# Moving the gathered rows out of the decay buffer, storing C straight from the scattered rows, and reordering work across the Pool, ScalarE, VectorE and TensorE queues

A Trainium2 kernel in raw Bass, reviewed for correctness before it was run.

## The reference

~~~python
import numpy as np
import jax
import jax.numpy as jnp
def _softmax(x, axis=-1):
    return jax.nn.softmax(x, axis=axis)
def _gelu(x):
    return jax.nn.gelu(x, approximate=True)
def _silu(x):
    return jax.nn.silu(x)
def _sigmoid(x):
    return jax.nn.sigmoid(x)
def _layernorm(x, axis=-1, eps=1e-05):
    m = jnp.mean(x, axis=axis, keepdims=True)
    v = jnp.var(x, axis=axis, keepdims=True)
    return (x - m) / jnp.sqrt(v + eps)
def _scatter_add(tgt, idx, src, axis=0):
    return tgt.at[idx].add(src)
def _segment_sum(src, seg, n):
    return jax.ops.segment_sum(src, seg, n)
kernel_name = 'mk_conv_preact_d2_conv_nchw1024_r4_456f6f'
def setup_inputs(seed: int=0):
    np.random.seed(seed)
    _w = jnp.asarray
    def _rec_inputs():
        import jax
        import jax.numpy as jnp
        _gk = jax.random.key(seed)
        x = -7.109e-05 + 0.9999 * jax.random.normal(jax.random.fold_in(_gk, 1), (16, 256, 32, 32), jnp.float32)
        return x
    x = _rec_inputs()
    def _L0_conv_setup():
        import jax, jax.numpy as jnp
        import numpy as np
        key = jax.random.key(seed)
        ks = jax.random.split(key, 7)
        B, C, H, W = (16, 256, 32, 32)
        E, R = (8, 16)
        return {'x': jax.random.normal(ks[0], (B, C, H, W), dtype=jnp.float32), 'W1': jax.random.normal(ks[1], (E, R, C), dtype=jnp.float32) * 0.03, 'b1': jax.random.normal(ks[2], (E, R), dtype=jnp.float32) * 0.01, 'W2': jax.random.normal(ks[3], (E, C, R), dtype=jnp.float32) * 0.03, 'b2': jax.random.normal(ks[4], (E, C), dtype=jnp.float32) * 0.01, 'Wg': jax.random.normal(ks[5], (E, C), dtype=jnp.float32) * 0.03, 'bg': jax.random.normal(ks[6], (E,), dtype=jnp.float32) * 0.01}
    _L0_conv_all = _L0_conv_setup()
    _L0_conv_in = {k: v for k, v in _L0_conv_all.items() if k in ('W1', 'b1', 'W2', 'b2', 'Wg', 'bg')}
    del _L0_conv_all
    def _L1_conv_setup():
        import jax, jax.numpy as jnp
        import numpy as np
        from jax import lax
        C1 = 256
        C2 = 256
        D_STATE = 8
        HEADS = 2
        D_INNER = 256
        D_HEAD = D_INNER // HEADS
        def _mobius_perm(mobius, H, W):
            ys, xs = jnp.meshgrid(jnp.linspace(-1.0, 1.0, H), jnp.linspace(-1.0, 1.0, W), indexing='ij')
            z = (xs + 1j * ys).reshape(-1).astype(jnp.complex64)
            perms = []
            for h in range(mobius.shape[0]):
                a, b, c, d = (mobius[h, 0], mobius[h, 1], mobius[h, 2], mobius[h, 3])
                s = jnp.sqrt(jnp.clip(jnp.abs(a * d - b * c), 0.001))
                a, b, c, d = (a / s, b / s, c / s, d / s)
                w = (a * z + b) / (c * z + d + 1e-06)
                score = jnp.real(w) + 1.3 * jnp.imag(w)
                perms.append(jnp.argsort(score))
            return jnp.stack(perms, 0)
        def _gather_last(v, idx):
            return jnp.take_along_axis(v, jnp.broadcast_to(idx, v.shape[:-1] + (idx.shape[-1],)), axis=-1)
        def _selective_scan(x, dt, A, Bt, Ct, D):
            Bsz, Hh, Dh, N = x.shape
            S = A.shape[-1]
            dA = jnp.exp(dt[:, :, None, :] * A[None, :, :, None])
            dB = dt[:, :, None, :] * Bt
            def step(h, inp):
                dA_t, dB_t, x_t, C_t = inp
                h = dA_t[:, :, None, :] * h + dB_t[:, :, None, :] * x_t[..., None]
                y_t = jnp.einsum('bhds,bhs->bhd', h, C_t)
                return (h, y_t)
            h0 = jnp.zeros((Bsz, Hh, Dh, S), x.dtype)
            inputs = (jnp.moveaxis(dA, -1, 0), jnp.moveaxis(dB, -1, 0), jnp.moveaxis(x, -1, 0), jnp.moveaxis(Ct, -1, 0))
            _, ys = lax.scan(step, h0, inputs)
            return jnp.moveaxis(ys, 0, -1) + D[None, :, None, None] * x
        key = jax.random.key(seed)
        ks = jax.random.split(key, 8)
        S = D_STATE
        x = jax.random.normal(ks[0], (8, C1, 32, 32), jnp.float32)
        in_proj_w = jax.random.normal(ks[1], (3 * D_INNER, C1), jnp.float32) / np.sqrt(C1)
        in_proj_b = jnp.zeros((3 * D_INNER,), jnp.float32)
        dw_w = jax.random.normal(ks[2], (D_INNER, 1, 3), jnp.float32) / np.sqrt(3.0)
        dw_b = jnp.zeros((D_INNER,), jnp.float32)
        dbc_w = jax.random.normal(ks[3], (HEADS * (1 + 2 * S), D_INNER), jnp.float32) / np.sqrt(D_INNER)
        dbc_b = jnp.zeros((HEADS * (1 + 2 * S),), jnp.float32)
        A_log = jnp.log(jnp.tile(jnp.arange(1, S + 1, dtype=jnp.float32), (HEADS, 1)))
        Dparam = jnp.ones((HEADS,), jnp.float32)
        mobius = jnp.tile(jnp.array([[1.0, 0.0, 0.0, 1.0]], jnp.float32), (HEADS, 1)) + 0.05 * jax.random.normal(ks[4], (HEADS, 4), jnp.float32)
        out_proj_w = jax.random.normal(ks[5], (C2, D_INNER), jnp.float32) / np.sqrt(D_INNER)
        out_proj_b = jnp.zeros((C2,), jnp.float32)
        return dict(x=x, in_proj_w=in_proj_w, in_proj_b=in_proj_b, dw_w=dw_w, dw_b=dw_b, dbc_w=dbc_w, dbc_b=dbc_b, A_log=A_log, Dparam=Dparam, mobius=mobius, out_proj_w=out_proj_w, out_proj_b=out_proj_b)
    _L1_conv_all = _L1_conv_setup()
    _L1_conv_in = {k: v for k, v in _L1_conv_all.items() if k in ('in_proj_w', 'in_proj_b', 'dw_w', 'dw_b', 'dbc_w', 'dbc_b', 'A_log', 'Dparam', 'mobius', 'out_proj_w', 'out_proj_b')}
    del _L1_conv_all
    return {'x': x, 'L0_conv_W1': _L0_conv_in['W1'], 'L0_conv_b1': _L0_conv_in['b1'], 'L0_conv_W2': _L0_conv_in['W2'], 'L0_conv_b2': _L0_conv_in['b2'], 'L0_conv_Wg': _L0_conv_in['Wg'], 'L0_conv_bg': _L0_conv_in['bg'], 'L1_conv_in_proj_w': _L1_conv_in['in_proj_w'], 'L1_conv_in_proj_b': _L1_conv_in['in_proj_b'], 'L1_conv_dw_w': _L1_conv_in['dw_w'], 'L1_conv_dw_b': _L1_conv_in['dw_b'], 'L1_conv_dbc_w': _L1_conv_in['dbc_w'], 'L1_conv_dbc_b': _L1_conv_in['dbc_b'], 'L1_conv_A_log': _L1_conv_in['A_log'], 'L1_conv_Dparam': _L1_conv_in['Dparam'], 'L1_conv_mobius': _L1_conv_in['mobius'], 'L1_conv_out_proj_w': _L1_conv_in['out_proj_w'], 'L1_conv_out_proj_b': _L1_conv_in['out_proj_b']}
def reference(x, L0_conv_W1, L0_conv_b1, L0_conv_W2, L0_conv_b2, L0_conv_Wg, L0_conv_bg, L1_conv_in_proj_w, L1_conv_in_proj_b, L1_conv_dw_w, L1_conv_dw_b, L1_conv_dbc_w, L1_conv_dbc_b, L1_conv_A_log, L1_conv_Dparam, L1_conv_mobius, L1_conv_out_proj_w, L1_conv_out_proj_b):
    import jax
    import jax.numpy as jnp
    def _L0_conv_ref(x, W1, b1, W2, b2, Wg, bg):
        import jax, jax.numpy as jnp
        import numpy as np
        y = jnp.mean(x, axis=(2, 3))
        gate = jax.nn.softmax(y @ Wg.T + bg, axis=1)
        h = jax.nn.relu(jnp.einsum('bc,erc->ber', y, W1) + b1)
        s = jnp.einsum('ber,ecr->bec', h, W2) + b2
        scale = jax.nn.sigmoid(jnp.einsum('bec,be->bc', s, gate))
        return x * scale[:, :, None, None]
    def _L1_conv_ref(x, in_proj_w, in_proj_b, dw_w, dw_b, dbc_w, dbc_b, A_log, Dparam, mobius, out_proj_w, out_proj_b):
        import jax, jax.numpy as jnp
        import numpy as np
        from jax import lax
        C1 = 256
        C2 = 256
        D_STATE = 8
        HEADS = 2
        D_INNER = 256
        D_HEAD = D_INNER // HEADS
        def _mobius_perm(mobius, H, W):
            ys, xs = jnp.meshgrid(jnp.linspace(-1.0, 1.0, H), jnp.linspace(-1.0, 1.0, W), indexing='ij')
            z = (xs + 1j * ys).reshape(-1).astype(jnp.complex64)
            perms = []
            for h in range(mobius.shape[0]):
                a, b, c, d = (mobius[h, 0], mobius[h, 1], mobius[h, 2], mobius[h, 3])
                s = jnp.sqrt(jnp.clip(jnp.abs(a * d - b * c), 0.001))
                a, b, c, d = (a / s, b / s, c / s, d / s)
                w = (a * z + b) / (c * z + d + 1e-06)
                score = jnp.real(w) + 1.3 * jnp.imag(w)
                perms.append(jnp.argsort(score))
            return jnp.stack(perms, 0)
        def _gather_last(v, idx):
            return jnp.take_along_axis(v, jnp.broadcast_to(idx, v.shape[:-1] + (idx.shape[-1],)), axis=-1)
        def _selective_scan(x, dt, A, Bt, Ct, D):
            Bsz, Hh, Dh, N = x.shape
            S = A.shape[-1]
            dA = jnp.exp(dt[:, :, None, :] * A[None, :, :, None])
            dB = dt[:, :, None, :] * Bt
            def step(h, inp):
                dA_t, dB_t, x_t, C_t = inp
                h = dA_t[:, :, None, :] * h + dB_t[:, :, None, :] * x_t[..., None]
                y_t = jnp.einsum('bhds,bhs->bhd', h, C_t)
                return (h, y_t)
            h0 = jnp.zeros((Bsz, Hh, Dh, S), x.dtype)
            inputs = (jnp.moveaxis(dA, -1, 0), jnp.moveaxis(dB, -1, 0), jnp.moveaxis(x, -1, 0), jnp.moveaxis(Ct, -1, 0))
            _, ys = lax.scan(step, h0, inputs)
            return jnp.moveaxis(ys, 0, -1) + D[None, :, None, None] * x
        Bsz, _, H, W = x.shape
        N = H * W
        heads, S = A_log.shape
        d_inner = dw_w.shape[0]
        d_head = d_inner // heads
        xz = jax.nn.silu(jnp.einsum('oc,bchw->bohw', in_proj_w, x) + in_proj_b[None, :, None, None])
        x_ssm, res, gate = jnp.split(xz, 3, axis=1)
        xf = x_ssm.reshape(Bsz, d_inner, N)
        xf = lax.conv_general_dilated(xf, dw_w, (1,), [(1, 1)], dimension_numbers=('NCH', 'OIH', 'NCH'), feature_group_count=d_inner) + dw_b[None, :, None]
        xf = jax.nn.silu(xf)
        x_h = xf.reshape(Bsz, heads, d_head, N)
        perm = _mobius_perm(mobius, H, W)
        x_h = _gather_last(x_h, perm[None, :, None, :])
        dbc = (jnp.einsum('oc,bcn->bon', dbc_w, xf) + dbc_b[None, :, None]).reshape(Bsz, heads, 1 + 2 * S, N)
        dt = jax.nn.softplus(dbc[:, :, 0])
        B_t = dbc[:, :, 1:1 + S]
        C_t = dbc[:, :, 1 + S:]
        dt = _gather_last(dt, perm[None, :, :])
        B_t = _gather_last(B_t, perm[None, :, None, :])
        C_t = _gather_last(C_t, perm[None, :, None, :])
        A = -jnp.exp(A_log)
        y_h = _selective_scan(x_h, dt, A, B_t, C_t, Dparam)
        inv = jnp.argsort(perm, axis=-1)
        y_h = _gather_last(y_h, inv[None, :, None, :])
        y = y_h.reshape(Bsz, d_inner, H, W)
        y = y * jax.nn.silu(gate) + res
        return jax.nn.silu(jnp.einsum('oc,bchw->bohw', out_proj_w, y) + out_proj_b[None, :, None, None])
    def _gn(v, G=32, eps=1e-05):
        B_, C_, H_, W_ = v.shape
        g = v.reshape(B_, G, C_ // G, H_, W_)
        m = jnp.mean(g, axis=(2, 3, 4), keepdims=True)
        s = jnp.var(g, axis=(2, 3, 4), keepdims=True)
        return ((g - m) / jnp.sqrt(s + eps)).reshape(v.shape)
    def _ln_c(v, eps=1e-06):
        m = jnp.mean(v, axis=1, keepdims=True)
        s = jnp.var(v, axis=1, keepdims=True)
        return (v - m) / jnp.sqrt(s + eps)
    def _ln_t(v, eps=1e-05):
        m = jnp.mean(v, axis=-1, keepdims=True)
        s = jnp.var(v, axis=-1, keepdims=True)
        return (v - m) / jnp.sqrt(s + eps)
    def _to_tokens(v):
        B_, C_, H_, W_ = v.shape
        return v.reshape(B_, C_, H_ * W_).transpose(0, 2, 1)
    def _from_tokens(t, like):
        B_, C_, H_, W_ = like.shape
        return t.transpose(0, 2, 1).reshape(B_, C_, H_, W_)
    x = x + _L0_conv_ref(_gn(x), L0_conv_W1, L0_conv_b1, L0_conv_W2, L0_conv_b2, L0_conv_Wg, L0_conv_bg)
    x = x + _L1_conv_ref(_gn(x), L1_conv_in_proj_w, L1_conv_in_proj_b, L1_conv_dw_w, L1_conv_dw_b, L1_conv_dbc_w, L1_conv_dbc_b, L1_conv_A_log, L1_conv_Dparam, L1_conv_mobius, L1_conv_out_proj_w, L1_conv_out_proj_b)
    return x
_drawn_inputs = setup_inputs
def setup_inputs(seed=0):
    import zlib
    import numpy as np
    out = dict(_drawn_inputs(seed))
    spreads = {'L1_conv_in_proj_b': (0.0, 0.311),
     'L1_conv_dw_b': (0.0, 0.8),
     'L1_conv_dbc_b': (0.0, 0.8),
     'L1_conv_Dparam': (1.0, 0.6),
     'L1_conv_out_proj_b': (0.0, 0.1)}
    factors = {'L0_conv_W1': 64.0,
     'L0_conv_b1': 64.0,
     'L0_conv_W2': 64.0,
     'L0_conv_b2': 64.0,
     'L0_conv_Wg': 64.0,
     'L0_conv_bg': 64.0,
     'L1_conv_A_log': 8.0,
     'L1_conv_mobius': 8.0}
    for name, (base, spread) in spreads.items():
        noise = np.random.default_rng([zlib.crc32(name.encode()), seed]).standard_normal(out[name].shape)
        drawn = base * np.exp(spread * noise) if base else spread * noise
        out[name] = jnp.asarray(drawn.astype(out[name].dtype))
    for name, factor in factors.items():
        out[name] = (out[name] * factor).astype(out[name].dtype)
    return out
~~~

## The kernel before

This version passed the check below.

Parts that the change does not touch are left out, as marked.

~~~python
import numpy as np
from contextlib import ExitStack
import concourse.bass as bass
from concourse import mybir
F32 = mybir.dt.float32
U32 = mybir.dt.uint32
ALU = mybir.AluOpType
ACT = mybir.ActivationFunctionType
AX = mybir.AxisListType
P = 128
B, C, IMG = 16, 256, 32
N = IMG * IMG
CT = C // P
H, S = 2, 8
E, R = 8, 16
NB = 2
PH = B // NB
NT = N // P
L = 16
CPT = P // L
NC = N // L
K1 = 1 + 2 * S
ROW = NB * (P + K1)
Q = NB * NT
HALF = 512
EPS = 1e-5
SEG, CUM, TOT = 0, Q * L, Q * L + Q
EEW = TOT + Q * CPT
CONST_WIDTHS = dict(ident=P, after=P, upto=P, ones=P, group=P, before=P, notbefore=P,
                    fromstart=L, chunk=CPT, causal=P, diag=L, gridcol=2 * NT)
CONST_AT = {}
# ... lines 32 to 35 left out
CONST_W = _at
PRM_P, PRM_A, PRM_B, PRM_BIAS, PRM_W = 0, 2, 4, 6, 12
# ... lines 38 to 50 left out
def build(nc, x_d, w1g_d, b1g_d, w2_d, b2_d, inw_d, inb_d, dww_d, dwb_d, dbcw_d, dbcb_d, alog_d,
          dpar_d, mob_d, outw_d, outb_d, const_d, out_d):
    with ExitStack() as ctx:
        def sb(name, width, dt=F32):
            return ctx.enter_context(nc.sbuf_tensor(name, [P, width], dt))
        def sem(name):
            return ctx.enter_context(nc.semaphore(name))
        def v(tensor, off, *dims, parts=P, p0=0):
            width = tensor.shape[1]
            assert off + sum(step * (count - 1) for step, count in dims) < width
            return bass.AP(tensor, p0 * width + off, [[width, parts]] + [list(d) for d in dims])
        xt_d = nc.dram_tensor("xt_scratch", [H * N, ROW], F32)
        yt_d = nc.dram_tensor("yt_scratch", [H * N, NB * P], F32)
        cd_d = nc.dram_tensor("cd_scratch", [H * N, S * NB], F32)
        CH = 4
# ... lines 66 to 93 left out
        W_OFF = S * EEW
        A_SUM, A_SQ = 400, 400 + B
        INB, DWW, DWB, OUTB, DBCB, ANEG, DPAR, MOB = 0, 6, 12, 14, 16, 50, 66, 68
        pj = [ctx.enter_context(nc.psum_tensor(f"pj{i}", [P, HALF], F32)) for i in range(4)]
        tp = [ctx.enter_context(nc.psum_tensor(f"tp{i}", [P, HALF], F32)) for i in range(2)]
        sg = ctx.enter_context(nc.psum_tensor("sg", [P, HALF], F32))
        st = ctx.enter_context(nc.psum_tensor("st", [P, HALF], F32))
        def const(name, *dims, off=0, parts=P):
            width = CONST_WIDTHS[name]
            return v(cst, CONST_AT[name] + off, *(dims or ((1, width),)), parts=parts)
# ... lines 104 to 156 left out
        A_U, R_U, G_U, E_U, O_U = NB * 4, H * NB * 2, NB * 4, NB * 4, NB * 4
        X_U, T_U, Y_U = NB * NT, H * NB * NT // 2, NB * H * 2
        AHEAD = 2
        def wait(eng, semaphore, value):
            if isinstance(value, int) and value <= 0:
                return
            eng.wait_ge(semaphore, value)
        def first(i):
            return isinstance(i, int) and i == 0
        def last_phase(i):
# ... lines 167 to 181 left out
        def _(sp):
# ... lines 183 to 188 left out
            sp.dma_start(cst[:, :], const_d).then_inc(grid_in, 16)
            sp.dma_start(v(small, MOB, (1, 8)), bcast(mob_d, 8)).then_inc(grid_in, 16)
            for b in range(NB):
                load_x(0, 0, b)
            sp.dma_start(v(small, ANEG, (1, 16)), bcast(alog_d, 16)).then_inc(weights_in, 16)
            sp.dma_start(v(small, DPAR, (1, 2)), bcast(dpar_d, 2)).then_inc(weights_in, 16)
            sp.dma_start(v(small, DBCB, (1, H * K1)), bcast(dbcb_d, H * K1)).then_inc(weights_in, 16)
            sp.dma_start(v(small, INB, (1, 6)), inb_d).then_inc(weights_in, 16)
            sp.dma_start(v(small, DWW, (1, 6)), dww_d).then_inc(weights_in, 16)
            sp.dma_start(v(small, DWB, (1, 2)), dwb_d).then_inc(weights_in, 16)
            sp.dma_start(v(small, OUTB, (1, 2)), outb_d).then_inc(weights_in, 16)
            for b in range(NB):
                load_x(1, 1, b)
            sp.dma_start(v(inw, 0, (3 * C, CT), (1, 3 * C)), inw_d).then_inc(weights_in, 16)
            sp.dma_start(v(outw, 0, (C, CT), (1, C)), outw_d).then_inc(weights_in, 16)
            sp.dma_start(v(dbcw, 0, (H * K1, CT), (1, H * K1)), dbcw_d).then_inc(weights_in, 16)
            sp.dma_start(v(xp, 0, (136, CT), (1, 136)), w1g_d).then_inc(weights_in, 16)
            sp.dma_start(v(xp, 272, (1, 136), parts=1), b1g_d).then_inc(weights_in, 16)
            sp.dma_start(v(xp, 408, (1, C)), w2_d).then_inc(weights_in, 16)
            sp.dma_start(v(xp, 664, (1, C), parts=E), b2_d).then_inc(weights_in, 16)
            for i in range(2, PH + 2):
                sp.wait_ge(stats_done, i - 1)
                sp.wait_ge(stats_done_a, i - 1)
                for b in range(NB):
                    load_x(i % PH, i % 2, b)
            def load_rows(i):
                sp.wait_ge(rows_scattered, 256 * (i + 1))
                if first(i):
                    sp.wait_ge(params_ready, 1)
                else:
                    sp.wait_ge(ch_used, T_U * i)
                for off, width, loaded in ((NB * P, NB * K1, dbc_rows_in), (0, NB * P, x_rows_in)):
                    sp.dma_start(v(xp, off, (ROW, H * NT), (1, width)),
                                 bass.AP(xt_d, off, [[ROW, P], [P * ROW, H * NT], [1, width]])).then_inc(loaded, 16)
            def store_c(i):
                sp.wait_ge(dbc_rows_in, 16 * (i + 1))
                sp.dma_start(bass.AP(cd_d, 0, [[S * NB, P], [P * S * NB, H * NT], [1, S * NB]]),
                             v(xp, NB * (P + 1 + S), (ROW, H * NT), (1, S * NB))).then_inc(c_stored, 16)
            def load_c(i):
                sp.wait_ge(c_stored, 16 * (i + 1))
                run = L * S * NB
                for h in range(H):
                    for c in range(CPT):
                        sp.dma_start(v(crow, h * NT * run, (run, NT), (1, run), parts=L, p0=c * L),
                                     bass.AP(cd_d, (h * NT * CPT + c) * run, [[0, L], [CPT * run, NT], [1, run]])).then_inc(crow_in[h], 16)
            def store_out(i, par, b):
                sp.wait_ge(out_ready, (i * NB + b + 1) * CT)
                at = i * NB + b
                dst = out_dram[:, at:at + 1] if isinstance(at, int) else out_dram[:, bass.ds(at, 1)]
                sp.dma_start(dst, v(xb[par], b * CT * N, (CT * N, 1), (N, CT), (1, N))).then_inc(out_stored[par][b], 16)
            def cycle(i, par, half, more):
                for h in range(H):
                    sp.wait_ge(r_drained, i * R_U + (h + 1) * 4)
                    sp.dma_start(bass.AP(yt_d, h * N * NB * P, [[NB * P, P], [P * NB * P, NT], [1, NB * P]]),
                                 v(rs, h * NT * NB * P, (NB * P, NT), (1, NB * P))).then_inc(y_stored[h], 16)
                if not last_phase(i):
                    load_rows(i + 1)
                    store_c(i + 1)
                store_out(i, par, 0)
                if not last_phase(i):
                    load_c(i + 1)
                store_out(i, par, 1)
                if more:
                    for b in range(NB):
                        sp.wait_ge(out_stored[par][b], 16 * (half + 1))
                        load_x(i + 2, par, b)
            load_rows(0)
            store_c(0)
            load_c(0)
            cycle(0, 0, 0, True)
            with sp.Fori(0, (PH - 4) // 2) as t:
                cycle(t * 2 + 1, 1, t, True)
                cycle(t * 2 + 2, 0, t + 1, True)
            for i in range(PH - 3, PH):
                cycle(i, i % 2, i // 2, i < PH - 2)
            for par in range(2):
                for b in range(NB):
                    sp.wait_ge(out_stored[par][b], 16 * (PH // 2))
        @block.gpsimd
        def _(pool):
            pool.wait_ge(params_ready, 1)
            def hold(semaphore, value):
                if isinstance(value, int) and value <= 0:
                    return
# ... lines 273 to 284 left out
            def weights_gate(i, par, b):
                hold(a_full, i * A_U + (b + 1) * 4)
                scaled(par, b, 0, 2 * C, wg_ready)
            def weights_residual(i, par):
                hold(e_full, i * E_U)
                for b in range(NB):
                    scaled(par, b, 1, C, wr_ready)
            def scatter(i, tiles):
                for nt in tiles:
                    hold(stage_ready, i * NT + nt + 1)
                    if nt == 0:
                        hold(dbc_rows_in, 16 * i)
                        hold(x_rows_in, 16 * i)
                    for h in range(H):
                        k = h * NT + nt
                        pool.indirect_dma_start(
                            out=xt_d.ap(), out_offset=bass.IndirectOffsetOnAxis(ap=idx[:, k:k + 1], axis=0),
                            in_=v(stage, (nt * H + h) * ROW, (1, ROW)), in_offset=None).then_inc(rows_scattered, 16)
            def gather(i, h):
                hold(y_stored[h], 16 * (i + 1))
                if h == 0:
                    hold(mblk_ready, H * (i + 1))
                    hold(hs_ready, H * NB * S * (i + 1))
                for nt in range(NT):
                    k = h * NT + nt
                    pool.indirect_dma_start(
                        out=v(big, k * NB * P, (1, NB * P)), out_offset=None, in_=yt_d.ap()[0:(h + 1) * N],
                        in_offset=bass.IndirectOffsetOnAxis(ap=idx[:, k:k + 1], axis=0)).then_inc(y_gathered[h], 16)
            def weigh(i, h):
                hold(ee_ready, i * H + h + 1)
                hold(crow_in[h], 16 * CPT * (i + 1))
                hold(m_step, (i * H + h) * 3)
                for s in range(S):
                    for b in range(NB):
                        last = nc.gpsimd.tensor_tensor(
                            v(big, W_OFF + (s * Q + b * NT) * L, (L, NT), (1, L)),
                            v(big, s * EEW + SEG + b * NT * L, (L, NT), (1, L)),
                            v(crow, h * NT * L * S * NB + s * NB + b, (L * S * NB, NT), (S * NB, L)), ALU.mult)
                last.then_inc(w_ready, 1)
            def first_tap(i, b):
                for ot in range(CT):
                    hold(a_drained, i * A_U + b * 4 + ot * 2 + 2)
                    hold(x_full, (i * NB + b) * NT)
                    nc.gpsimd.tensor_scalar(v(xf, ot * N, (1, N)), v(xs, ot * (N + 2), (1, N)), v(small, DWW + ot * 3, (1, 1)), 0.0,
                                            ALU.mult, ALU.add).then_inc(conv_step[ot], 1)
            def cycle(i, par, half):
                more = not last_phase(i)
                weigh(i, 0)
                if more:
                    if not first(i):
                        hold(pcur_ready, i + 2)
                        weights_x(i + 1, 1 - par, 0)
                    weights_x(i + 1, 1 - par, 1)
                weights_residual(i, par)
                weigh(i, 1)
                if more:
                    weights_gate(i + 1, 1 - par, 0)
                    weights_gate(i + 1, 1 - par, 1)
                    first_tap(i + 1, 1)
                gather(i, 0)
                if more:
                    scatter(i + 1, range(0, 2))
                gather(i, 1)
                if more:
                    scatter(i + 1, range(2, NT))
            hold(pcur_ready, 1)
            for b in range(NB):
                weights_x(0, 0, b)
            for b in range(NB):
                weights_gate(0, 0, b)
            first_tap(0, 1)
            hold(ranks_ready, 1)
            scatter(0, range(NT))
            hold(pcur_ready, 2)
            weights_x(1, 1, 0)
            phases(pool, cycle)
        @block.scalar
        def _(act):
            def did(ins):
                ins.then_inc(setup_a, 1)
            act.wait_ge(setup_v, V_MOB)
            did(nc.scalar.activation(v(small, MOB + 10, (1, 2)), v(small, MOB + 8, (1, 2)), ACT.Sqrt))
            def statistics(i):
                if i:
# ... lines 369 to 398 left out
            def project(i, par, b, ot):
                act.wait_ge(pcur_ready, i + 1)
                if b or not first(i):
                    act.wait_ge(conv_step[ot], (i * NB + b) * 3)
                for nt in range(2):
                    k = b * 4 + ot * 2 + nt
                    act.wait_ge(a_full, i * A_U + k + 1)
                    nc.scalar.activation(v(xs, ot * (N + 2) + 1 + nt * HALF, (1, HALF)), pj[k % 4][:, :], ACT.Silu,
                                         bias=bias(par, b, ot)).then_inc(a_drained, 1)
            def convolved(i, b):
                for ot in range(CT):
                    act.wait_ge(conv_step[ot], (i * NB + b + 1) * 3)
                    nc.scalar.activation(v(xf, ot * N, (1, N)), v(xf, ot * N, (1, N)), ACT.Silu,
                                         bias=v(small, DWB + ot, (1, 1))).then_inc(xf_ready, 1)
            def softplus(i):
                act.wait_ge(sp_v, i * 9 + 1)
                nc.scalar.activation(v(dts, 32, (1, 32)), v(dts, 0, (1, 32)), ACT.Exp, scale=-1.0).then_inc(sp_a, 1)
                act.wait_ge(sp_v, i * 9 + 2)
                nc.scalar.activation(v(dts, 96, (1, 32)), v(dts, 64, (1, 32)), ACT.Ln).then_inc(sp_a, 1)
            def decays(i, h):
                act.wait_ge(sg_full, i * H + h + 1)
                if h == 0:
                    wait(act, y_full, i * Y_U)
                else:
                    act.wait_ge(w_ready, i * H + h)
                    act.wait_ge(hs_ready, (i * H + h) * NB * S)
                for s in range(S):
                    last = nc.scalar.activation(v(big, s * EEW, (1, EEW)), v(sg, 0, (1, EEW)), ACT.Exp,
                                                scale=v(small, ANEG + h * S + s, (1, 1)))
                last.then_inc(ee_ready, 1)
            def rows_out(i, b):
                if b == 0:
                    wait(act, rows_scattered, 256 * i)
                for nt in range(NT):
                    act.wait_ge(x_full, i * X_U + b * NT + nt + 1)
                    o = nt * H * ROW
                    nc.scalar.copy(v(stage, o + b * P, (ROW, H), (1, P)), v(tp[nt % 2], 0, (P, H), (1, P)))
                    nc.scalar.copy(v(stage, o + NB * P + b, (ROW, H), (NB, K1)),
                                   v(tp[nt % 2], 2 * P, (K1, H), (1, K1))).then_inc(x_drained, 1)
            def turned(i, h, ks):
                for k in ks:
                    u = h * 8 + k
                    act.wait_ge(t_full, i * T_U + u + 1)
                    wait(act, ch_used, i * T_U + u + 1 - CH)
                    nc.scalar.copy(v(ch, (u % CH) * 2 * P, (1, 2 * P)), v(tp[u % 2], 0, (1, 2 * P))).then_inc(t_drained, 1)
            def result(i, h, b):
                if h == 0 and b == 0:
                    wait(act, out_ready, i * NB * CT)
                act.wait_ge(ch_used, i * T_U + (h * NB + b) * 4 + 4)
                for e in range(2):
# ... lines 449 to 451 left out
            def results(i, h, turned_before=0):
# ... lines 453 to 455 left out
                result(i, h, 1)
            def gate(i, par, units):
                for k in units:
                    b, ct, nt = k // 4, k // 2 % 2, k % 2
                    if k == 0:
                        wait(act, o_full, i * O_U)
                    act.wait_ge(g_full, i * G_U + k + 1)
                    nc.scalar.activation(v(gt, (b * CT + ct) * N + nt * HALF, (1, HALF)), pj[k % 4][:, :], ACT.Silu,
# ... lines 464 to 468 left out
            def residual(i, par, units=range(E_U)):
# ... lines 470 to 472 left out
                elif units[0] == 0:
                    act.wait_ge(rows_scattered, 256 * PH)
                for k in units:
                    ct, b, nt = k // 4, k // 2 % 2, k % 2
# ... lines 477 to 479 left out
            def x_again(i, par):
                for b in range(NB):
# ... lines 482 to 485 left out
                    last.then_inc(x1_ready, 1)
            def output(i, b):
                act.wait_ge(z_ready, i * 4 + 3 + b)
                for ot in range(CT):
                    for nt in range(2):
                        k = b * 4 + ot * 2 + nt
                        act.wait_ge(o_full, i * O_U + k + 1)
                        nc.scalar.activation(v(rs, (b * CT + ot) * N + nt * HALF, (1, HALF)), pj[k % 4][:, :], ACT.Silu,
                                             bias=v(small, OUTB + ot, (1, 1))).then_inc(o_drained, 1)
            def cycle(i, par, half):
                more = not last_phase(i)
# ... lines 497 to 506 left out
                if not more:
                    residual(i, par, range(0, 4))
                if more:
                    for ot in range(CT):
                        project(i + 1, 1 - par, 0, ot)
                results(i, 0, AHEAD)
                if more:
                    convolved(i + 1, 0)
                    rows_out(i + 1, 0)
                    for ot in range(CT):
                        project(i + 1, 1 - par, 1, ot)
                if not more:
                    residual(i, par, range(4, 8))
                turned(i, 1, range(0, 4 + AHEAD))
                result(i, 1, 0)
                if more:
                    convolved(i + 1, 1)
                turned(i, 1, range(4 + AHEAD, 8))
                result(i, 1, 1)
                if more:
                    rows_out(i + 1, 1)
                for ct in range(CT):
                    gate_again(i, 1, ct)
                if more:
                    residual(i, par)
                x_again(i, par)
                output(i, 0)
                if more:
                    softplus(i + 1)
                output(i, 1)
            for ot in range(CT):
                project(0, 0, 0, ot)
            convolved(0, 0)
            for ot in range(CT):
                project(0, 0, 1, ot)
            rows_out(0, 0)
            gate(0, 0, range(0, 4))
            convolved(0, 1)
            rows_out(0, 1)
            gate(0, 0, range(4, 8))
            for ct in range(CT):
                gate_again(0, 0, ct)
# ... lines 549 to 551 left out
        def _(dve):
# ... lines 553 to 614 left out
            MINE = 4 * H * NT
# ... lines 616 to 638 left out
            U = CT * B
            MEAN, SQ, T = 1024, 1024 + U, 1024 + 2 * U
# ... lines 641 to 659 left out
            MG, RSTD = v(dts, 32, (1, U)), v(dts, 128, (1, U))
# ... lines 661 to 687 left out
            SC, A_, B_ = v(dts, 96, (1, U)), v(dts, 160, (1, U)), v(dts, 192, (1, U))
# ... lines 689 to 719 left out
            def take_params(i, par):
                if not (isinstance(i, int) and i < 2):
                    dve.wait_ge(x1_ready, (i - 1) * NB)
                    dve.wait_ge(e_drained, (i - 1) * E_U)
                src = (v(prm, i * NB * PRM_W, (1, NB * PRM_W)) if isinstance(i, int)
                       else prm[:, bass.ds(i * (NB * PRM_W), NB * PRM_W)])
                nc.vector.tensor_copy(v(pcur, par * NB * PRM_W, (1, NB * PRM_W)), src).then_inc(pcur_ready, 1)
            def convolve(i, b):
                for ot in range(CT):
                    step = (i * NB + b) * 3
                    dst = v(xf, ot * N, (1, N))
                    tap = lambda k: v(xs, ot * (N + 2) + k, (1, N))
                    wt = lambda k: v(small, DWW + ot * 3 + k, (1, 1))
                    if b == 0:
                        dve.wait_ge(a_drained, i * A_U + ot * 2 + 2)
                        wait(dve, x_full, i * X_U)
                        nc.vector.tensor_scalar(dst, tap(0), wt(0), None, ALU.mult).then_inc(conv_step[ot], 1)
                    for k in (1, 2):
                        dve.wait_ge(conv_step[ot], step + k)
                        nc.vector.scalar_tensor_tensor(dst, tap(k), wt(k), dst, ALU.mult, ALU.add).then_inc(conv_step[ot], 1)
            def add_bias(i):
                for nt in range(NT):
                    dve.wait_ge(x_drained, i * X_U + NT + nt + 1)
                    d = v(stage, nt * H * ROW + NB * P, (ROW, H), (NB, K1), (1, NB))
                    nc.vector.tensor_tensor(d, d, v(small, DBCB, (K1, H), (1, K1), (0, NB)), ALU.add).then_inc(stage_ready, 1)
            HQ = H * Q
            AXO, UO, WO, LO, MO, DO = 0, 32, 64, 96, 128, 192
            DB, DBE, CS = 0, Q * S, 2 * Q * S
            def part(h, off):
                return h * NT * ROW + NB * P + off
            def softplus(i):
                d = lambda off: v(dts, off, (1, HQ))
                s0 = i * 9
                dve.wait_ge(dbc_rows_in, 16 * (i + 1))
                wait(dve, sg_full, i * H)
                for h in range(H):
                    raw = v(xp, part(h, 0), (1, NB), (ROW, NT))
# ... lines 757 to 779 left out
                nc.vector.tensor_tensor(v(rseg, 0, (L, HQ), (1, L)), v(dts, DO, (1, HQ), (0, L)),
                                        const("fromstart", (0, HQ), (1, L)), ALU.mult).then_inc(r_ready, 1)
                nc.vector.tensor_tensor(v(rtot, 0, (CPT, HQ), (1, CPT)), v(dts, DO, (1, HQ), (0, CPT)),
                                        const("chunk", (0, HQ), (1, CPT)), ALU.mult).then_inc(r_ready, 1)
            def scans(i, h, b):
                ih = i * H + h
                dve.wait_ge(st_full, ih * NB + b + 1)
                wait(dve, t_full, (ih - 1) * 8 + (b + 1) * 4)
                for s in range(S):
                    nc.vector.tensor_tensor_scan(
                        v(hs, (b * (NC + 1) + 1) * S + s, (S, NC)), v(big, s * EEW + TOT + b * NC, (1, NC)),
                        v(st, s, (S, NC)), 0.0, ALU.mult, ALU.add).then_inc(hs_ready, 1)
            def factors(i, h):
                ih = i * H + h
# ... lines 794 to 800 left out
                nc.vector.tensor_tensor(v(bc8, DBE, (S, Q), (1, S)), v(bc8, DB, (S, Q), (1, S)),
                                        v(big, SEG + L - 1, (L, Q), (EEW, S)), ALU.mult).then_inc(bc_step, 1)
                for b in range(NB):
                    last = nc.vector.tensor_tensor(
                        v(bc8, CS + b * NT * S, (S, NT), (1, S)), v(xp, part(h, NB * (1 + S) + b), (ROW, NT), (NB, S)),
                        v(big, CUM + b * NT, (1, NT), (EEW, S)), ALU.mult)
                last.then_inc(bc_step, 1)
                wait(dve, st_full, ih * NB)
                dve.wait_ge(bc_step, ih * 3 + 2)
                nc.vector.tensor_tensor(v(bblk, 0, (CPT * S, Q), (S, CPT), (1, S)), v(bc8, DBE, (S, Q), (0, CPT), (1, S)),
                                        const("chunk", (0, Q), (1, CPT), (0, S)), ALU.mult).then_inc(bblk_ready, 1)
            def turned_factors(i, h):
                ih = i * H + h
                dve.wait_ge(bc_step, ih * 3 + 3)
                wait(dve, t_full, ih * 8)
                nc.vector.tensor_tensor(v(cblk, 0, (CPT * S, Q), (S, CPT), (1, S)), v(bc8, CS, (S, Q), (0, CPT), (1, S)),
                                        const("chunk", (0, Q), (1, CPT), (0, S)), ALU.mult).then_inc(cblk_ready, 1)
            def token_weights(i, h):
                ih = i * H + h
                dve.wait_ge(w_ready, ih + 1)
                W = v(big, W_OFF, (Q * L, S), (L, Q), (1, L))
                nc.vector.tensor_tensor(W, W, v(bc8, DB, (1, S), (S, Q), (0, L)), ALU.mult).then_inc(m_step, 1)
                dve.wait_ge(m_step, ih * 3 + 1)
                nc.vector.tensor_reduce(m16[:, :], v(big, W_OFF, (1, Q * L), (Q * L, S)), AX.X, ALU.add).then_inc(m_step, 1)
                dve.wait_ge(m_step, ih * 3 + 2)
                nc.vector.scalar_tensor_tensor(v(m16, 0, (L, Q), (1, L)), const("diag", (0, Q), (1, L)),
                                               v(small, DPAR + h, (1, 1)), v(m16, 0, (L, Q), (1, L)),
                                               ALU.mult, ALU.add).then_inc(m_step, 1)
                dve.wait_ge(m_step, ih * 3 + 3)
                wait(dve, ch_used, ih * 8)
                nc.vector.tensor_tensor(v(mblk, 0, (P, Q), (L, CPT), (1, L)), v(m16, 0, (L, Q), (0, CPT), (1, L)),
                                        const("causal", (0, Q), (L, CPT), (1, L)), ALU.mult).then_inc(mblk_ready, 1)
            def gated(i, h, b):
                dve.wait_ge(g_ready, (i * NB + b) * CT + h + 1)
                for nq in range(2):
                    k = (h * NB + b) * 2 + nq
                    dve.wait_ge(y_full, i * Y_U + k + 1)
                    half_gate = v(gt, (b * CT + h) * N + nq * HALF, (1, HALF))
                    nc.vector.tensor_tensor(half_gate, v(tp[k % 2], 0, (1, HALF)), half_gate, ALU.mult).then_inc(y_drained, 1)
            def add_residual(i, h, b):
                o = (b * CT + h) * N
                dve.wait_ge(y_drained, i * Y_U + h * 4 + b * 2 + 2)
                dve.wait_ge(e_drained, i * E_U + h * 4 + b * 2 + 2)
                nc.vector.tensor_tensor(v(gt, o, (1, N)), v(gt, o, (1, N)), v(residual_at(i), o, (1, N)), ALU.add).then_inc(z_ready, 1)
            def output(i, par, b):
                dve.wait_ge(x1_ready, i * NB + b + 1)
                for ot in range(CT):
# ... lines 848 to 893 left out
        def _(pe):
            U = CT * B
            MEAN, T = 1024, 1024 + 2 * U
# ... lines 897 to 901 left out
            pe.wait_ge(setup_v, V_STATS)
            nc.tensor.matmul(v(tp[0], 0, (1, 2 * U)), const("group"), v(rs, MEAN, (1, 2 * U)), start=True, stop=True).then_inc(setup_p, 1)
            pe.wait_ge(setup_v, V_Y)
            for ct in range(CT):
# ... lines 906 to 910 left out
            nc.tensor.transpose(v(tp[0], 0, (1, B)), v(bc8, 8, (1, P), parts=B), ident16)
            nc.tensor.transpose(v(tp[0], P, (1, B), parts=E), v(bc8, 0, (1, E), parts=B), ident16).then_inc(setup_p, 1)
            pe.wait_ge(setup_v, V_HIDT)
            for ct in range(CT):
# ... lines 915 to 918 left out
            pe.wait_ge(setup_v, V_STATS2)
            nc.tensor.matmul(v(tp[0], 0, (1, 2 * U)), const("group"), v(rs, MEAN, (1, 2 * U)), start=True, stop=True).then_inc(setup_p, 1)
            pe.wait_ge(setup_v, V_Q)
            for ot in range(6):
# ... lines 923 to 927 left out
            def pj_slot(k, own, own_base, before):
                if k < 4:
                    if before:
                        wait(pe, before[0], before[1] - 3 + k)
                else:
                    pe.wait_ge(own, own_base + k - 3)
                return pj[k % 4]
            def tp_slot(k, own, own_base, before):
                if k < 2:
                    if before:
                        wait(pe, before[0], before[1] - 1 + k)
                else:
                    pe.wait_ge(own, own_base + k - 1)
# ... lines 941 to 953 left out
            def rows(i, b, before, tiles=range(NT)):
                pe.wait_ge(xf_ready, (i * NB + b + 1) * CT)
                for nt in tiles:
# ... lines 957 to 960 left out
                    for ct in range(CT):
                        last = nc.tensor.matmul(v(o, 2 * P, (1, H * K1)), tile(ct), v(dbcw, ct * H * K1, (1, H * K1)),
                                                start=(ct == 0), stop=(ct == CT - 1))
                    last.then_inc(x_full, 1)
            def segments(i, h):
                wait(pe, ee_ready, i * H + h)
                nc.tensor.matmul(v(sg, SEG, (1, Q * L)), const("after"), v(rseg, h * Q * L, (1, Q * L)), start=True, stop=True)
                nc.tensor.matmul(v(sg, CUM, (1, Q)), const("upto"), v(dts, 192 + h * Q, (1, Q)), start=True, stop=True)
# ... lines 969 to 972 left out
            def chunk_sums(i, h, b):
                wait(pe, hs_ready, ((i * H + h) * NB + b) * S)
                if h == 0 and b == 0:
                    pe.wait_ge(x_rows_in, 16 * (i + 1))
# ... lines 977 to 981 left out
            def turn(i, h, k, before):
                b, gp = divmod(k, 4)
                o = tp_slot(k, t_drained, i * T_U + h * 8, before)
                if gp == 0:
                    pe.wait_ge(cblk_ready, i * H + h + 1)
                    pe.wait_ge(hs_ready, ((i * H + h) * NB + b + 1) * S)
                nc.tensor.transpose(v(o, 0, (1, P)), v(cblk, (b * NT + 2 * gp) * CPT * S, (1, P)), const("ident"))
                nc.tensor.transpose(v(o, P, (1, P)), v(hs, (b * (NC + 1) + 2 * gp * CPT) * S, (1, P)), const("ident")).then_inc(t_full, 1)
            def within(i, h, b, tiles, before):
                if tiles[0] == 0:
                    pj_slot(2 * b + 1, None, None, before)
                    pe.wait_ge(mblk_ready, i * H + h + 1)
                for g in tiles:
                    gp, e = divmod(g, 2)
# ... lines 996 to 1007 left out
            def results(i, h, before_t, before_r, turned_before=0, between=None):
                for k in range(turned_before, 2):
                    turn(i, h, k, before_t)
                for b in range(NB):
# ... lines 1012 to 1016 left out
                    if b == 0:
                        turn(i, h, 4, before_t)
                        turn(i, h, 5, before_t)
                        if between:
                            between()
            def gate(i, par, units, before):
                for k in units:
                    b = k // 4
# ... lines 1025 to 1030 left out
                for k in units:
                    o = pj_slot(k - restart, e_drained, i * E_U + restart, before)
                    part(o, par, k // 2 % 2, 1, k // 4, k % 2).then_inc(e_full, 1)
            def turn_back(i, h, before, images=range(NB)):
                pe.wait_ge(y_gathered[h], 128 * (i + 1))
                for k in (h * 4 + b * 2 + half for b in images for half in range(2)):
                    b, nq = k // 2 % 2, k % 2
                    o = tp_slot(k, y_drained, i * Y_U, before)
                    for e in range(4):
                        last = nc.tensor.transpose(v(o, e * P, (1, P)), v(big, (h * NT + nq * 4 + e) * NB * P + b * P, (1, P)), const("ident"))
                    last.then_inc(y_full, 1)
            def output(i, before):
                for k in range(O_U):
                    b, ot, nt = k // 4, k // 2 % 2, k % 2
                    if k % 4 == 0:
                        pe.wait_ge(z_ready, i * 4 + 3 + b)
                    o = pj_slot(k, o_drained, i * O_U, before)
                    for h in range(CT):
                        last = nc.tensor.matmul(o[:, :], v(outw, h * C + ot * P, (1, P)),
                                                v(gt, (b * CT + h) * N + nt * HALF, (1, HALF)), start=(h == 0), stop=(h == CT - 1))
                    last.then_inc(o_full, 1)
            def cycle(i, par, half):
                more = not last_phase(i)
                nxt = (i + 1, 1 - par, half + par)
                before_g = (o_drained, i * O_U)
                before_t = (x_drained, X_U) if first(i) else (y_drained, i * Y_U)
                g_all = (g_drained, (i + 1) * G_U)
                pe.wait_ge(r_ready, i * 2 + 2)
                segments(i, 0)
                if first(i):
                    chunk_sums(i, 0, 0)
                    segments(i, 1)
                    chunk_sums(i, 0, 1)
                else:
                    gate(i, par, range(0, 4), before_g)
                    chunk_sums(i, 0, 0)
                    segments(i, 1)
                    gate(i, par, range(4, 5), before_g)
                    chunk_sums(i, 0, 1)
                    gate(i, par, range(5, 8), before_g)
                for k in range(AHEAD):
                    turn(i, 0, k, before_t)
                if not more:
                    residual(i, par, range(0, 4), g_all)
                elif not first(i):
                    project(*nxt, 0, g_all)
                results(i, 0, before_t, (a_drained, (i + 1) * A_U + 4) if more else (e_drained, i * E_U + 4), AHEAD,
                        between=lambda: chunk_sums(i, 1, 0))
                r_half = (r_drained, i * R_U + 4)
# ... lines 1080 to 1116 left out
V_MOB = 6
V_STATS = 54
V_VAR1 = 58
V_Y = 62
V_MAX = 65
V_HID = 69
V_HIDT = 70
V_STATS2 = 85
V_VAR2 = 89
V_DIAG = 35
V_Q = 92
P_EXPERT = 4
def kernel(**inputs):
# ... lines 1130 to 1159 left out
    for name, a in arrays.items():
        a = np.ascontiguousarray(a)
        feeds[f"in_{name}"] = a
        args.append(nc.dram_tensor(f"in_{name}", a.shape, mybir.dt.from_np(a.dtype), kind="ExternalInput").ap())
    out = nc.dram_tensor("out_0", (B, C, N), F32, kind="ExternalOutput").ap()
# ... lines 1165 to 1168 left out
~~~

## The change

The gather of `y` now lands in `crow`, whose contents are dead once both heads are weighed. `big` is thereby freed earlier, and the next phase's decays no longer carry a `y_full` wait for the transposes back. `store_c` copies C directly from `xt_d` to `cd_d`, so it need not wait for the row load. The first convolution tap of the second image moves from Pool to VectorE, two gate units are issued ahead of the `r_ready` wait, and softplus runs after both outputs with its activation table loaded in advance.

~~~diff
--- before.py
+++ after.py
@@ -210,23 +210,23 @@
                 sp.wait_ge(stats_done, i - 1)
                 sp.wait_ge(stats_done_a, i - 1)
                 for b in range(NB):
                     load_x(i % PH, i % 2, b)
+            def store_c(i):
+                sp.wait_ge(rows_scattered, 256 * (i + 1))
+                sp.dma_start(bass.AP(cd_d, 0, [[S * NB, P], [P * S * NB, H * NT], [1, S * NB]]),
+                             bass.AP(xt_d, NB * (P + 1 + S), [[ROW, P], [P * ROW, H * NT], [1, S * NB]])).then_inc(c_stored, 16)
             def load_rows(i):
-                sp.wait_ge(rows_scattered, 256 * (i + 1))
                 if first(i):
                     sp.wait_ge(params_ready, 1)
                 else:
                     sp.wait_ge(ch_used, T_U * i)
                 for off, width, loaded in ((NB * P, NB * K1, dbc_rows_in), (0, NB * P, x_rows_in)):
                     sp.dma_start(v(xp, off, (ROW, H * NT), (1, width)),
                                  bass.AP(xt_d, off, [[ROW, P], [P * ROW, H * NT], [1, width]])).then_inc(loaded, 16)
-            def store_c(i):
-                sp.wait_ge(dbc_rows_in, 16 * (i + 1))
-                sp.dma_start(bass.AP(cd_d, 0, [[S * NB, P], [P * S * NB, H * NT], [1, S * NB]]),
-                             v(xp, NB * (P + 1 + S), (ROW, H * NT), (1, S * NB))).then_inc(c_stored, 16)
-            def load_c(i):
+            def load_c(i, turned):
                 sp.wait_ge(c_stored, 16 * (i + 1))
+                wait(sp, y_full, turned)
                 run = L * S * NB
                 for h in range(H):
                     for c in range(CPT):
                         sp.dma_start(v(crow, h * NT * run, (run, NT), (1, run), parts=L, p0=c * L),
@@ -241,21 +241,21 @@
                     sp.wait_ge(r_drained, i * R_U + (h + 1) * 4)
                     sp.dma_start(bass.AP(yt_d, h * N * NB * P, [[NB * P, P], [P * NB * P, NT], [1, NB * P]]),
                                  v(rs, h * NT * NB * P, (NB * P, NT), (1, NB * P))).then_inc(y_stored[h], 16)
                 if not last_phase(i):
+                    store_c(i + 1)
                     load_rows(i + 1)
-                    store_c(i + 1)
                 store_out(i, par, 0)
                 if not last_phase(i):
-                    load_c(i + 1)
+                    load_c(i + 1, i * Y_U + Y_U)
                 store_out(i, par, 1)
                 if more:
                     for b in range(NB):
                         sp.wait_ge(out_stored[par][b], 16 * (half + 1))
                         load_x(i + 2, par, b)
+            store_c(0)
             load_rows(0)
-            store_c(0)
-            load_c(0)
+            load_c(0, 0)
             cycle(0, 0, 0, True)
             with sp.Fori(0, (PH - 4) // 2) as t:
                 cycle(t * 2 + 1, 1, t, True)
                 cycle(t * 2 + 2, 0, t + 1, True)
@@ -294,22 +294,22 @@
                     hold(stage_ready, i * NT + nt + 1)
                     if nt == 0:
                         hold(dbc_rows_in, 16 * i)
                         hold(x_rows_in, 16 * i)
+                        hold(c_stored, 16 * i)
                     for h in range(H):
                         k = h * NT + nt
                         pool.indirect_dma_start(
                             out=xt_d.ap(), out_offset=bass.IndirectOffsetOnAxis(ap=idx[:, k:k + 1], axis=0),
                             in_=v(stage, (nt * H + h) * ROW, (1, ROW)), in_offset=None).then_inc(rows_scattered, 16)
             def gather(i, h):
                 hold(y_stored[h], 16 * (i + 1))
                 if h == 0:
-                    hold(mblk_ready, H * (i + 1))
-                    hold(hs_ready, H * NB * S * (i + 1))
+                    hold(w_ready, H * (i + 1))
                 for nt in range(NT):
                     k = h * NT + nt
                     pool.indirect_dma_start(
-                        out=v(big, k * NB * P, (1, NB * P)), out_offset=None, in_=yt_d.ap()[0:(h + 1) * N],
+                        out=v(crow, k * NB * P, (1, NB * P)), out_offset=None, in_=yt_d.ap()[0:(h + 1) * N],
                         in_offset=bass.IndirectOffsetOnAxis(ap=idx[:, k:k + 1], axis=0)).then_inc(y_gathered[h], 16)
             def weigh(i, h):
                 hold(ee_ready, i * H + h + 1)
                 hold(crow_in[h], 16 * CPT * (i + 1))
@@ -320,29 +320,23 @@
                             v(big, W_OFF + (s * Q + b * NT) * L, (L, NT), (1, L)),
                             v(big, s * EEW + SEG + b * NT * L, (L, NT), (1, L)),
                             v(crow, h * NT * L * S * NB + s * NB + b, (L * S * NB, NT), (S * NB, L)), ALU.mult)
                 last.then_inc(w_ready, 1)
-            def first_tap(i, b):
-                for ot in range(CT):
-                    hold(a_drained, i * A_U + b * 4 + ot * 2 + 2)
-                    hold(x_full, (i * NB + b) * NT)
-                    nc.gpsimd.tensor_scalar(v(xf, ot * N, (1, N)), v(xs, ot * (N + 2), (1, N)), v(small, DWW + ot * 3, (1, 1)), 0.0,
-                                            ALU.mult, ALU.add).then_inc(conv_step[ot], 1)
             def cycle(i, par, half):
                 more = not last_phase(i)
                 weigh(i, 0)
                 if more:
                     if not first(i):
                         hold(pcur_ready, i + 2)
                         weights_x(i + 1, 1 - par, 0)
                     weights_x(i + 1, 1 - par, 1)
+                weigh(i, 1)
                 weights_residual(i, par)
-                weigh(i, 1)
                 if more:
                     weights_gate(i + 1, 1 - par, 0)
+                gather(i, 0)
+                if more:
                     weights_gate(i + 1, 1 - par, 1)
-                    first_tap(i + 1, 1)
-                gather(i, 0)
                 if more:
                     scatter(i + 1, range(0, 2))
                 gather(i, 1)
                 if more:
@@ -351,9 +345,8 @@
             for b in range(NB):
                 weights_x(0, 0, b)
             for b in range(NB):
                 weights_gate(0, 0, b)
-            first_tap(0, 1)
             hold(ranks_ready, 1)
             scatter(0, range(NT))
             hold(pcur_ready, 2)
             weights_x(1, 1, 0)
@@ -410,19 +403,17 @@
                     act.wait_ge(conv_step[ot], (i * NB + b + 1) * 3)
                     nc.scalar.activation(v(xf, ot * N, (1, N)), v(xf, ot * N, (1, N)), ACT.Silu,
                                          bias=v(small, DWB + ot, (1, 1))).then_inc(xf_ready, 1)
             def softplus(i):
+                nc.scalar.preload_act_table_set("natural_log_exp_and_others")
                 act.wait_ge(sp_v, i * 9 + 1)
                 nc.scalar.activation(v(dts, 32, (1, 32)), v(dts, 0, (1, 32)), ACT.Exp, scale=-1.0).then_inc(sp_a, 1)
                 act.wait_ge(sp_v, i * 9 + 2)
                 nc.scalar.activation(v(dts, 96, (1, 32)), v(dts, 64, (1, 32)), ACT.Ln).then_inc(sp_a, 1)
             def decays(i, h):
                 act.wait_ge(sg_full, i * H + h + 1)
-                if h == 0:
-                    wait(act, y_full, i * Y_U)
-                else:
-                    act.wait_ge(w_ready, i * H + h)
-                    act.wait_ge(hs_ready, (i * H + h) * NB * S)
+                wait(act, w_ready, i * H + h)
+                wait(act, hs_ready, (i * H + h) * NB * S)
                 for s in range(S):
                     last = nc.scalar.activation(v(big, s * EEW, (1, EEW)), v(sg, 0, (1, EEW)), ACT.Exp,
                                                 scale=v(small, ANEG + h * S + s, (1, 1)))
                 last.then_inc(ee_ready, 1)
@@ -518,11 +509,11 @@
                 if not more:
                     residual(i, par, range(4, 8))
                 turned(i, 1, range(0, 4 + AHEAD))
                 result(i, 1, 0)
+                turned(i, 1, range(4 + AHEAD, 8))
                 if more:
                     convolved(i + 1, 1)
-                turned(i, 1, range(4 + AHEAD, 8))
                 result(i, 1, 1)
                 if more:
                     rows_out(i + 1, 1)
                 for ct in range(CT):
@@ -530,11 +521,11 @@
                 if more:
                     residual(i, par)
                 x_again(i, par)
                 output(i, 0)
+                output(i, 1)
                 if more:
                     softplus(i + 1)
-                output(i, 1)
             for ot in range(CT):
                 project(0, 0, 0, ot)
             convolved(0, 0)
             for ot in range(CT):
@@ -729,12 +720,11 @@
                     step = (i * NB + b) * 3
                     dst = v(xf, ot * N, (1, N))
                     tap = lambda k: v(xs, ot * (N + 2) + k, (1, N))
                     wt = lambda k: v(small, DWW + ot * 3 + k, (1, 1))
-                    if b == 0:
-                        dve.wait_ge(a_drained, i * A_U + ot * 2 + 2)
-                        wait(dve, x_full, i * X_U)
-                        nc.vector.tensor_scalar(dst, tap(0), wt(0), None, ALU.mult).then_inc(conv_step[ot], 1)
+                    dve.wait_ge(a_drained, i * A_U + b * 4 + ot * 2 + 2)
+                    wait(dve, x_full, i * X_U + b * NT)
+                    nc.vector.tensor_scalar(dst, tap(0), wt(0), None, ALU.mult).then_inc(conv_step[ot], 1)
                     for k in (1, 2):
                         dve.wait_ge(conv_step[ot], step + k)
                         nc.vector.scalar_tensor_tensor(dst, tap(k), wt(k), dst, ALU.mult, ALU.add).then_inc(conv_step[ot], 1)
             def add_bias(i):
@@ -1036,9 +1026,9 @@
                 for k in (h * 4 + b * 2 + half for b in images for half in range(2)):
                     b, nq = k // 2 % 2, k % 2
                     o = tp_slot(k, y_drained, i * Y_U, before)
                     for e in range(4):
-                        last = nc.tensor.transpose(v(o, e * P, (1, P)), v(big, (h * NT + nq * 4 + e) * NB * P + b * P, (1, P)), const("ident"))
+                        last = nc.tensor.transpose(v(o, e * P, (1, P)), v(crow, (h * NT + nq * 4 + e) * NB * P + b * P, (1, P)), const("ident"))
                     last.then_inc(y_full, 1)
             def output(i, before):
                 for k in range(O_U):
                     b, ot, nt = k // 4, k // 2 % 2, k % 2
@@ -1054,16 +1044,18 @@
                 nxt = (i + 1, 1 - par, half + par)
                 before_g = (o_drained, i * O_U)
                 before_t = (x_drained, X_U) if first(i) else (y_drained, i * Y_U)
                 g_all = (g_drained, (i + 1) * G_U)
+                if not first(i):
+                    gate(i, par, range(0, 2), before_g)
                 pe.wait_ge(r_ready, i * 2 + 2)
                 segments(i, 0)
                 if first(i):
                     chunk_sums(i, 0, 0)
                     segments(i, 1)
                     chunk_sums(i, 0, 1)
                 else:
-                    gate(i, par, range(0, 4), before_g)
+                    gate(i, par, range(2, 4), before_g)
                     chunk_sums(i, 0, 0)
                     segments(i, 1)
                     gate(i, par, range(4, 5), before_g)
                     chunk_sums(i, 0, 1)
~~~

## The check

The check is the build for the chip, then a run in the instruction-level simulator with its race detector on. The run must end, and the outputs must be finite and agree with the reference within bounds. The ways it can end:

A. it passes
B. a data race: two accesses to the same memory (SBUF, PSUM or DRAM) that nothing orders, a PSUM bank conflict among them
C. a semaphore race: a wait that different increments can meet, or an increment or clear that is not ordered with a wait and can change what the wait sees
D. deadlock or hang: instructions wait on each other for ever, whether the build finds the cycle, the simulator stops, or the run times out
E. NaN or inf turns up in an output or on the way
F. wrong values: finite, but they differ from the reference by more than the check allows
G. a read of memory that was never written or still holds another tile's data, or an access out of bounds
H. the build refuses the kernel: no space, an operand or instruction that the hardware rules do not allow, or a check of the builder such as low-precision accumulation
I. the chip stops the program with an error

## The review, before the run

**`crow` as gather target.**
- Size: `load_c` fills H·NT·run = 2·8·256 = 4096 columns. The gather fills 16·NB·P = 4096, so it fits, and the head halves coincide (0–2047, 2048–4095).
- Gather after `weigh`'s read: both weighs precede `gather(i, 0)` on Pool, and `hold(w_ready, H * (i + 1))` waits for both to complete.
- Gather after `load_c(i)`'s write: `weigh` has already held `crow_in[h]` at 128(i+1).
- `load_c(i+1)` after TensorE's read: `wait(sp, y_full, turned)` with `i * Y_U + Y_U` = 8(i+1). `turn_back` gives 8 increments a phase. `load_c(0, 0)` skips the wait correctly.
- No cycle: of what SP issues in its cycle i, `y_full` of phase i depends only on the `y_stored` transfers, which SP issues earlier in that cycle.

**`big` and the decays.**
- Decays write columns 0–3199 and W starts at 3200.
- Pool's SEG reads are closed by `w_ready` at i·H+h.
- The scans' TOT reads are closed by `hs_ready` at (i·H+h)·16.
- `factors` reads SEG and CUM before `bblk`. The chunk sums consume `bblk` and the scans wait for `st_full`, so `hs_ready` covers those reads too. This is the rule already used for h = 1.
- W is still guarded by `m_step`.

**`xt_d` and `cd_d`.**
- `store_c` waits for `rows_scattered` 256(i+1), which is 16 scatters × 16. `load_rows` follows on the same queue.
- The next scatter now holds `c_stored` 16·i, so `xt_d` is not overwritten during the copy.
- `cd_d` is rewritten only after `rows_scattered` of the next phase. Pool issued that scatter after holding both `crow_in` counts, so the old reads are finished.
- The source offset NB·(P+1+S) and both shapes equal the former ones.
- `load_c(0, 0)` still comes after the `params_ready` wait.

**First tap on VectorE.**
- The waits `a_drained` i·8+b·4+ot·2+2 and `x_full` i·16+b·8 equal those of `first_tap`.
- `conv_step` still rises by 3 per image and tile.
- VectorE used to wait at the same place for Pool's increment, so no new wait edge appears.

**Pool order.**
- `weights_residual` now follows `weigh(i, 1)`. The critical case is the last phase, where TensorE wants those weights before `results(i, 0)`.
- `weigh(i, 1)` needs `decays(i, 1)`, `crow_in[1]` and `token_weights(i, 0)`. These depend on `segments(i, 1)` and the head 0 chunk sums, which TensorE issues before that residual.
- `decays(i, 1)` is not in the visible tail of the ScalarE cycle, so it must stand in the hidden head, before the residual.
- `gather(i, 0)` no longer waits behind `weights_gate(..., 1)`, which loosens the gather; `weights_gate(..., 1)` now stands behind it, and its consumers are only the next phase's gate units 4 to 7.

**TensorE gate split.** Units 0 and 1 wait for `o_drained` at 8i−3 and 8i−2, which are the drains of output units 4 and 5 in the same `pj` banks. They need nothing from `r_ready`. The function already accepted ranges starting at 4 and 5.

**ScalarE order.**
- `turned(i, 1, 6..7)` before `convolved(i+1, 1)` is safe if TensorE does not run `rows(i+1, 1)` before turn 7. `tp_slot` for k ≥ 2 waits only on its own `t_drained`. `result(i, 1, 0)` has already seen the needed `ch_used`.
- `output(i, 1)` before `softplus(i+1)` needs `z_ready` 4i+4. It would deadlock only if VectorE ran `softplus(i+1)` before `add_residual(i, 1, 1)`. That VectorE cycle is not shown. Row loading for i+1 follows `gather(i, 1)` on Pool, so the late position is the natural one.

**Numerics.** The arithmetic is unchanged apart from the first tap's engine. The table set holds both exp and ln, as the Trainium skill's page "ScalarE: Activation LUTs" lists.

**Least trusted:** the softplus move against the hidden VectorE order, then `preload_act_table_set`, whose acceptance by the builder cannot be confirmed from the text.

Chances: A 77%, B 6%, C 1%, D 7%, E 1%, F 2%, G 1%, H 5%, I 0%.

Forecast: A

## The result

The version passed the check. It also gave the right result on a Trainium2 chip.

## Which parts matter

Each of these was run through the same check:

- the change without its part at lines 522 to 736 (from `if more:`) of the kernel before: deadlocked ("DeadlockException: Deadlock detected! / simulate(): machine quiescent with 29 timeline(s) still parked — deadlock: /   core 0 I-105: parked on SemWait { wait: SyncWait { sync_type: semaphore, id: 110, ant_name: Some("rows_scattered"), wait_mode: sem_ge_imm, wait_value: Some(256), wait_reg: None }, receive_overhead_ns: 0 }")

## Why

**The new home of the gathered rows.** `gather` and `turn_back` were switched together from `big` to `crow`, with the same index `(h * NT + ...) * NB * P`. The 4096 columns written equal H·NT·run, so each head's gathered rows replace exactly that head's C rows.

The wait that states the new dependency is on SP: `wait(sp, y_full, turned)` with `turned = i * Y_U + Y_U`, that is 8(i+1). The earlier `store_out(i, par, 0)` does not name it. Image 0's output waits for `z_ready` 4i+3, so by the semaphores alone the last gated piece it needs is head 1, image 0, which is `y_full` 8i+6. TensorE's queue order goes further: `output` is one unbroken loop whose unit 4 waits for `z_ready` 4i+4, which needs all eight `y_full` units, so every `turn_back` must stand ahead of that loop. Since matmuls complete in program order, image 0's output then follows the last transposes, and `store_out(i, par, 0)` follows them too if `out_ready` follows `o_drained`, whose lines are not shown. The wait on SP makes that order explicit (not run without it).

In the other direction, `hold(w_ready, H * (i + 1))` puts the gather after both `weigh` reads. By the code, each head's `y_stored` already follows its `weigh` through `r_drained`, `mblk_ready` and `token_weights`. This hold therefore looks like a second guard (not run without it).

**Decays without the `y_full` wait.** `big` no longer receives gathered rows, so its readers in the phases are `weigh`, the scans, `factors` and the token weights. `wait(act, w_ready, i * H + h)` covers `weigh`'s SEG reads. `wait(act, hs_ready, (i * H + h) * NB * S)` covers the scans and the VectorE work queued ahead of them. Had only one of `gather` and `turn_back` moved, the transposes would have read other bytes.

**C stored from `xt_d`.** `store_c` waits for 256(i+1), which is 16 scatters of 16. Its offset NB·(P+1+S) is the column it used in `xp`. The new `hold(c_stored, 16 * i)` protects `xt_d` from the next scatter. `weigh`'s `hold(crow_in[h], ...)` already implies it, because `load_c` is issued after the same `c_stored` count.

**The first tap.** This is the move that the part-left-out run decides. Leaving out lines 522 to 736 restores the `if b == 0:` guard in `convolve`, while Pool's `first_tap` stays deleted. After image 0, `conv_step` is 3. `convolve(0, 1)` first waits for 3 + 1 = 4, and nothing produces the fourth increment.

The starvation then spreads in code order:
- ScalarE's `convolved(0, 1)` wants 6 and stands before `rows_out(0, 1)`.
- TensorE's `rows(0, 1)` wants `xf_ready` 4.
- `add_bias(0)` wants `x_drained` 9, so `stage_ready` never rises.
- Pool's `scatter(0, range(NT))` waits for `stage_ready`.
- SP's `store_c(0)` waits for `rows_scattered` 256, which matches the printed wait.

So a missing producer, not a cycle, stops that variant. In the full change VectorE supplies 3 increments per image and tile, and its waits `i * A_U + b * 4 + ot * 2 + 2` and `i * X_U + b * NT` are Pool's former ones.

**The early gate units.** Units 0 and 1 belong to image 0, whose weights come from `weights_gate(i + 1, 1 - par, 0)`, still ahead of `gather(i, 0)` on Pool. Their bank waits are `o_drained` 8i−3 and 8i−2.

**Not settled.** The left-out part also holds the two ScalarE reorderings. The variant stops in the first phase, before either could matter, so only the full pass speaks for them. Most of the VectorE cycle order is not printed. No run isolates the `crow`, `store_c`, Pool-order or gate moves.

## On a chip

In general a simulator pass leaves open whether accesses that the chip overlaps in its own timing stay in order; the Trainium skill's page "DMA: Bandwidth & Descriptors" says that only the full completion count shows that a transfer has landed, and the DMA hand-overs traced here wait for such counts. This version also gave the right result on a Trainium2 chip, which shows agreement in what was run there and not that every timing is covered.

## The review in hindsight

The forecast was right. The deciding step was to match each new hand-over to a count: `crow` against `y_full` 8(i+1), and `conv_step` still rising by 3 per image and tile. The part-left-out run confirms the weight of the second: with VectorE's share of the tap removed, the count stops at 3 and the run deadlocks.

One step was looser than it reads. "`factors` reads SEG and CUM before `bblk`. The chunk sums consume `bblk` and the scans wait for `st_full`, so `hs_ready` covers those reads too." Of `bc_step`, the `bblk` instruction waits only for `ih * 3 + 2`, while the CUM reads carry the third increment. What covers CUM is that its reads stand ahead of `bblk` in VectorE's in-order queue, with the scans behind, and not the count that `bblk` waits for. The conclusion holds.

The review also did not notice that two new holds on Pool, `w_ready` in `gather` and `c_stored` in `scatter`, guard accesses that other waits already order. The `y_full` wait on SP may be doubled too, by TensorE's queue order through `output` and `store_out(i, par, 0)`, but part of that path is not printed.

## What to carry to other kernels

When a step moves from one engine to another, count the increments of its semaphore over one whole trip on both sides: removing the old producer without adding the new one starves the later waits that need those increments, and the wait that gets reported can lie several engines away. When a variant with a part left out fails, check which of the bundled edits explains the failure before crediting the others.
